# A change to a kernel

A Trainium2 kernel in raw Bass. Each change is traced through the code before it is run; then its result is given, and at the end why.

## The inputs

The reference program's inputs, by name, type and shape:

~~~text
x: float32 [2, 2048, 512]
ctx_1024: float32 [2, 128, 512]
mask_Bx1x1xS2_ik0: int32 [2, 1, 1, 128]
mask_1x1xSxS2_ik0: int32 [1, 1, 2048, 128]
g_xattn: float32 [1]
g_ffn: float32 [1]
L0_xattn_Wq: float32 [512, 512]
L0_xattn_bq: float32 [512]
L0_xattn_Wk: float32 [512, 512]
L0_xattn_bk: float32 [512]
L0_xattn_Wv: float32 [512, 512]
L0_xattn_bv: float32 [512]
L0_ffn_router: float32 [512, 8]
L0_ffn_experts_gate: float32 [8, 512, 256]
L0_ffn_experts_up: float32 [8, 512, 256]
L0_ffn_experts_down: float32 [8, 256, 512]
L0_ffn_shared_gate: float32 [512, 512]
L0_ffn_shared_up: float32 [512, 512]
L0_ffn_shared_down: float32 [512, 512]
~~~

## The kernel

This version passes the check below. Parts that the changes do not touch are left out, as marked.

~~~python
from contextlib import ExitStack
import concourse.bass as bass
import numpy as np
from concourse import mybir
F32, F16 = mybir.dt.float32, mybir.dt.float16
I32, U32 = mybir.dt.int32, mybir.dt.uint32
ALU = mybir.AluOpType
ACT = mybir.ActivationFunctionType
AX = mybir.AxisListType
RMAX = bass.bass_isa.ReduceOp.max
P = 128
B, S, E = 2, 2048, 512
T = 128
H, D = 16, 32
NX, DX, DS, TOP = 8, 256, 512, 2
TOK = B * S
NT = TOK // P
EC = E // P
HG = H // EC
REGION = TOK
SLOTS = TOK * TOP // P + NX
LISTS = (NX + 1) * REGION
EPS = 1e-5
MASKED = -1e30
LOWEST = -3e38
X_SCALE = 1024.0
W_TOP = 16384.0
TINY = 2.0 ** -100
EXPONENT = 0x7F800000
def build(nc, x, ctx_t, pad, sub, gates, wq_t, wk_t, wv_t, bq, bk, bv, router, w_gu, w_down, s_gu, s_down, out):
# ... lines 31 to 33 left out
    HALF = NT // B
    x1_dram = nc.dram_tensor("x1_rows", [TOK, E], F32).ap()
    xn_dram = nc.dram_tensor("normed_rows", [TOK, E], F32).ap()
    list_dram = nc.dram_tensor("token_of_row", [LISTS, 1], I32).ap()
    y_dram = nc.dram_tensor("expert_rows", [SLOTS * P, E], F32).ap()
    with ExitStack() as ctx:
        def sb(name, shape, dt=F32):
            return ctx.enter_context(nc.sbuf_tensor(name, shape, dt))
        def sems(names):
            return [ctx.enter_context(nc.semaphore(n)) for n in names.split()]
        bank = [ctx.enter_context(nc.psum_tensor(f"bank{i}", [P, 512], F32)) for i in range(8)]
        GU = NX * EC * 2 * DX
        SGU = EC * 2 * DS
# ... lines 47 to 52 left out
        before = sb("before", [P, P], F16)
        ones = sb("ones", [P, P], F16)
# ... lines 55 to 58 left out
        gate = sb("gate", [P, 2])
# ... lines 60 to 67 left out
        expert_no = sb("expert_no", [P, NX])
        region_at = sb("region_at", [P, NX])
        token_no = sb("token_no", [P, HALF, B], I32)
        zeros_i = sb("zeros_i", [P, LISTS // P], I32)
        seen = sb("seen", [P, NX], F16)
        prob_all = sb("prob_all", [P, NT * TOP])
        row_list = sb("row_list", [P, NT * TOP])
# ... lines 75 to 77 left out
        ARENA = 21 * 1024
        arena = sb("arena", [P, ARENA])
        top = [0]
        def carve(cols):
            top[0] += cols
            assert top[0] <= ARENA, top[0]
            return arena[:, top[0] - cols:top[0]]
# ... lines 85 to 91 left out
        x_in = [carve(E) for _ in range(2)]
        x_res = [carve(E) for _ in range(2)]
        wq_raw = arena[:, top[0] - 4 * E:top[0]]
        xn = [carve(E) for _ in range(2)]
        x_hi, x_lo = carve(E // 2).bitcast(F16), carve(E // 2).bitcast(F16)
        q_t = [carve(E) for _ in range(2)]
        attn = carve(E)
        x1 = [carve(E) for _ in range(2)]
        xn2 = [carve(E) for _ in range(2)]
# ... lines 101 to 108 left out
        stats = [carve(6) for _ in range(2)]
        stats2 = [carve(6) for _ in range(2)]
        mv, mv2 = [carve(2) for _ in range(2)], [carve(2) for _ in range(2)]
        norm, norm2 = [carve(3) for _ in range(2)], [carve(3) for _ in range(2)]
        inv_sum = carve(H)
        logit_top, logit_neg = carve(NX), carve(1)
        r_exp, r_sum, r_inv, r_prob, r_top = carve(NX), carve(1), carve(1), carve(NX), carve(NX)
        r_idx = carve(NX).bitcast(U32)
        r_idxf = carve(TOP)
        first = [carve(NX) for _ in range(2)]
        second = [carve(NX) for _ in range(2)]
        chosen = [carve(NX // 2).bitcast(F16) for _ in range(2)]
        at_row = carve(NX)
        junk = [carve(NX) for _ in range(2)]
        row_f = carve(TOP)
        row_i = [carve(TOP).bitcast(U32) for _ in range(2)]
# ... lines 125 to 158 left out
        x_here, res_here, xn2_out, x1_out, rows_out = (sems(f"{n}0 {n}1") for n in ("x_here", "res_here", "xn2_out", "x1_out", "rows_out"))
# ... lines 160 to 163 left out
        dve_passed, pool_passed, peak_step = sems("dve_passed pool_passed peak_step")
        const_set, pool_set, peak_set, scale_set, prep_hi, prep_lo, kv_mm, kv_set, gate_set = sems(
            "const_set pool_set peak_set scale_set prep_hi prep_lo kv_mm kv_set gate_set")
        ln1_stats, ln1_mv, ln1_eps, ln1_std, ln1_norm, xn_ready = sems("ln1_stats ln1_mv ln1_eps ln1_std ln1_norm xn_ready")
        xt_done, hi_ready, lo_ready, q_done, q_ready = sems("xt_done hi_ready lo_ready q_done q_ready")
        sub_set, mask_half, mask_set = sems("sub_set mask_half mask_set")
        s_done, max_done, shift_done, exp_done, pt_done, pt_ready, av_done, neg_done = sems(
            "s_done max_done shift_done exp_done pt_done pt_ready av_done neg_done")
        inv_done, attn_done = sems("inv_done0 inv_done1"), sems("attn_done0 attn_done1")
        x1_ready, ln2_stats, ln2_mv, ln2_eps, ln2_std, xn2_ready = sems(
            "x1_ready ln2_stats ln2_mv ln2_eps ln2_std xn2_ready")
        x2t_done, x2t_ready, logits_done, logit_shift, r_exp_done, r_inv_done, r_top_done = sems(
            "x2t_done x2t_ready logits_done logit_shift r_exp_done r_inv_done r_top_done")
        r_idx_done, first_done, chosen_done, rank_done, at_row_done, row_f_done, row_ready, tok_ready, seen_done, seen_zero = sems(
            "r_idx_done first_done chosen_done rank_done at_row_done row_f_done row_ready tok_ready seen_done seen_zero")
# ... lines 179 to 184 left out
        def tile(J, v, lag, deep=2, span=2):
            return span * J + (v - lag), span // deep * J + (v - lag) // deep, (v - lag) % deep
        def live(n, total):
            return not isinstance(n, int) or 0 <= n < total
        def need(eng, sem, value):
            if not isinstance(value, int) or value > 0:
                eng.wait_ge(sem, value)
        def hold(eng, passed_by, *waits):
            for sem, value in waits:
                need(eng, sem, value)
            if not all(isinstance(value, int) for _, value in waits):
                eng.sem_inc(passed_by, 1)
        def pipeline(eng, body, total, lag, span=2, beside=None):
            head = (lag + 2 + span - 1) // span
            def written_out(its):
                for it in its:
                    body(it // span, it % span)
                    if beside is not None:
                        beside(it)
            written_out(range(head * span))
            with eng.Fori(head, total // span) as J:
                for v in range(span):
                    body(J, v)
            written_out(range(total, total + lag))
        def group(n, k, of=EC):
            return n * of + k + 1
        RANK_AT = 320
        def rank_before(n):
            return n + 4 if not isinstance(n, int) else min(n + 4, NT)
        LAG1, LAG2, LAG3, SPAN2 = 7, 3, 3, 4
        HEAD1 = (LAG1 + 3) // 2 * 2
        CH = 2048
        chunks = [(gu_raw, gu, i * CH) for i in range(GU // CH)] + [(sgu_raw, sgu, i * CH) for i in range(SGU // CH)]
# ... lines 218 to 220 left out
        STAGES = NX * (DX // P) * E // CH
        stage = [wd[:, i * CH:(i + 1) * CH] for i in range(STAGES)]
        per_tail = -(-len(chunks) // LAG1)
        def chunk_src(i):
            n = GU // CH
            return w_gu_flat[:, i * CH:(i + 1) * CH] if i < n else s_gu_flat[:, (i - n) * CH:(i - n + 1) * CH]
        block = ctx.enter_context(nc.Block())
        @block.sync
        def _(sp):
# ... lines 230 to 234 left out
            sp.dma_start(wq_raw, wq_t.rearrange("p c n -> p (c n)")).then_inc(wq_in, 16)
            sp.wait_ge(prep_lo, 1)
            def body(J, v):
                n, j, u = tile(J, v, 5)
                if live(n, NT):
                    sp.wait_ge(x1_ready, n + 1)
                    sp.dma_start(x1_dram[bass.ds(j * P + u * S, P), :], x1[u]).then_inc(x1_out[u], 16)
                n, j, u = tile(J, v, 6)
                if live(n, NT):
                    sp.wait_ge(xn2_ready, n + 1)
                    sp.dma_start(xn_dram[bass.ds(j * P + u * S, P), :], xn2[u]).then_inc(xn2_out[u], 16)
                n, j, u = tile(J, v, 0)
                if live(n, NT):
                    need(sp, xn_ready, n - 1)
                    sp.dma_start(x_in[u], x_tiles[bass.ds(j + u * HALF, 1)].rearrange("a p d -> (a p) d")).then_inc(x_here[u], 16)
                    if u == 0:
                        need(sp, sub_set, j)
                        sp.dma_start(sub_raw, sub_tiles[bass.ds(j, 1)].rearrange("a p d -> (a p) d")).then_inc(sub_here, 16)
                n, j, u = tile(J, v, 3)
                if live(n, NT):
                    need(sp, x1_ready, n - 1)
                    sp.dma_start(x_res[u], x_tiles[bass.ds(j + u * HALF, 1)].rearrange("a p d -> (a p) d")).then_inc(res_here[u], 16)
            def beside(it):
                if it < NT:
                    return
                for i in range((it - NT) * per_tail + STAGES, min((it - NT + 1) * per_tail + STAGES, len(chunks))):
                    sp.wait_ge(prep_lo, i - STAGES + 2)
                    sp.dma_start(stage[i % STAGES], chunk_src(i)).then_inc(chunk_in[i % STAGES], 16)
# ... lines 263 to 265 left out
            for u in range(2):
                sp.wait_ge(x1_out[u], 16 * HALF)
                sp.wait_ge(xn2_out[u], 16 * HALF)
                sp.wait_ge(rows_out[u], 16 * TOP * HALF)
            sp.wait_ge(plan_ready, 2)
# ... lines 271 to 273 left out
            def body2(J, v):
                s, j, u = tile(J, v, 0, 4, SPAN2)
                if live(s, SLOTS):
                    need(sp, xg_here[u], 16 * j)
                    r = sp.value_load(slot_row[0:1, bass.ds(s, 1)], min_val=0, max_val=LISTS - P)
                    sp.dma_start(id_in[u], list_dram[bass.ds(r, P), :]).then_inc(id_here[u], 16)
# ... lines 280 to 282 left out
            def body3(J, v):
                n, j, u = tile(J, v, 0)
                if live(n, NT):
                    need(sp, ft_done, n - 1)
                    sp.dma_start(f_x[u], xn_dram[bass.ds(j * P + u * S, P), :]).then_inc(f_x_here[u], 16)
                n, j, u = tile(J, v, 1)
                if live(n, NT):
                    need(sp, f_out_ready, n - 1)
                    sp.dma_start(f_x1[u], x1_dram[bass.ds(j * P + u * S, P), :]).then_inc(f_x1_here[u], 16)
            pipeline(sp, body3, NT, LAG3)
        @block.gpsimd
        def _(pool):
# ... lines 295 to 317 left out
            def body(J, v):
                def shift(k):
                    n, j, u = tile(J, v, 3)
                    if live(n, NT):
                        pool.wait_ge(max_done, group(n, k))
                        sc = score[u].rearrange("p (h t) -> p h t", h=H)[:, k * HG:(k + 1) * HG, :]
                        mx = peaks_of[u][:, k * HG:(k + 1) * HG].unsqueeze(2).to_broadcast([P, HG, T])
                        g.tensor_tensor(sc, sc, mx, ALU.subtract).then_inc(shift_done, 1)
                shift(0)
                n, j, u = tile(J, v, 2)
                if live(n, NT):
                    if u == 0:
                        hold(pool, pool_passed, (sub_here, 16 * (j + 1)))
                        g.tensor_scalar(sub_bias, sub_raw, 0.0, MASKED, ALU.is_equal, ALU.mult).then_inc(sub_set, 1)
                    pool.wait_ge(sub_set, j + 1)
                    need(pool, max_done, group(n - 2, EC - 1))
                    g.tensor_tensor(mask_bias[u], sub_bias, pad_keep[:, u, :], ALU.mult).then_inc(mask_half, 1)
                shift(1)
                if live(n, NT):
                    pool.wait_ge(mask_half, n + 1)
                    g.tensor_tensor(mask_bias[u], mask_bias[u], pad_bias[:, u, :], ALU.add).then_inc(mask_set, 1)
                n, j, u = tile(J, v, 0)
                if live(n, NT):
                    hold(pool, pool_passed, (ln1_mv, n + 1))
                    g.tensor_scalar(norm[u][:, 0:1], mv[u][:, 1:2], EPS, None, ALU.add).then_inc(ln1_eps, 1)
                    pool.wait_ge(ln1_eps, n + 1)
                    g.tensor_tensor(norm[u][:, 1:2], norm[u][:, 0:1], half_power[:, :], ALU.pow).then_inc(ln1_std, 1)
                    hold(pool, pool_passed, (ln1_std, n + 1))
                    g.tensor_scalar(norm[u][:, 2:3], mv[u][:, 0:1], norm[u][:, 1:2], -1.0, ALU.mult, ALU.mult).then_inc(ln1_norm, 1)
                shift(2)
                n, j, u = tile(J, v, 4)
                if live(n, NT):
                    hold(pool, pool_passed, (ln2_mv, n + 1))
                    g.tensor_scalar(norm2[u][:, 0:1], mv2[u][:, 1:2], EPS, None, ALU.add).then_inc(ln2_eps, 1)
                    pool.wait_ge(ln2_eps, n + 1)
                    g.tensor_tensor(norm2[u][:, 1:2], norm2[u][:, 0:1], half_power[:, :], ALU.pow).then_inc(ln2_std, 1)
                n, j, u = tile(J, v, 7)
                if live(n, NT):
                    need(pool, rows_out[u], 16 * TOP * j)
                    g.tensor_copy(tok_i[u], token_no[:, :, :].rearrange("p j b -> p (j b)")[:, bass.ds(n, 1)]).then_inc(tok_ready, 1)
                    hold(pool, pool_passed, (tok_ready, n + 1), (row_ready, n + 1))
                    for k in range(TOP):
                        g.indirect_dma_start(list_dram, bass.IndirectOffsetOnAxis(ap=row_i[u][:, k:k + 1], axis=0),
                                             tok_i[u], None).then_inc(rows_out[u], 16)
            def beside(it):
                if it == HEAD1 - 1:
                    pool.wait_ge(peak_set, 2)
                    g.partition_all_reduce(peak_all[:, 1:2], peak[:, 15:16], P, RMAX).then_inc(scale_set, 1)
            pipeline(pool, body, NT, LAG1, beside=beside)
            g.drain().then_inc(pass1_over, 1)
            pool.wait_ge(pass1_over, 4)
            g.iota(step_at, [[P, NT]], base=0, channel_multiplier=0, allow_small_or_imprecise_dtypes=True).then_inc(plan_iota, 1)
            g.iota(below.rearrange("p (e f) -> p e f", e=NX), [[1, NX], [-1, NX]], base=0, channel_multiplier=0,
                   allow_small_or_imprecise_dtypes=True).then_inc(plan_iota, 1)
            g.iota(slot_no, [[1, SLOTS]], base=0, channel_multiplier=0, allow_small_or_imprecise_dtypes=True).then_inc(plan_iota, 1)
            pool.wait_ge(pass1_over, 5)
            def body2(J, v):
                s, j, u = tile(J, v, 0, 4, SPAN2)
                if live(s, SLOTS):
                    hold(pool, pool_passed, (gt_done, s - 3), (id_here[u], 16 * (j + 1)))
                    g.indirect_dma_start(xg[u], None, xn_dram, bass.IndirectOffsetOnAxis(ap=id_in[u], axis=0)).then_inc(xg_here[u], 16)
# ... lines 379 to 381 left out
            def body3(J, v):
                n, j, u = tile(J, v, 0)
                if live(n, NT):
                    need(pool, f_y_here[u], 16 * TOP * j)
                    for k in range(TOP):
                        g.tensor_copy(f_idx[u][k], row_all[:, bass.ds(n * TOP + k, 1)]).then_inc(f_idx_ready, 1)
                    hold(pool, pool_passed, (f_idx_ready, n * TOP + TOP), (f_c2_done, n - 1))
                    for k in range(TOP):
                        g.indirect_dma_start(f_y[u][k], None, y_dram, bass.IndirectOffsetOnAxis(ap=f_idx[u][k], axis=0)).then_inc(f_y_here[u], 16)
            pipeline(pool, body3, NT, LAG3)
        @block.scalar
        def _(act):
# ... lines 394 to 403 left out
            def body(J, v):
                n, j, u = tile(J, v, 2)
                if live(n, NT):
                    act.wait_ge(xt_done, n + 1)
                    need(act, q_done, n)
                    a.activation(x_hi, bank[0][:, :], ACT.Copy, scale=X_SCALE).then_inc(hi_ready, 1)
                def take_probs(k):
                    n, j, u = tile(J, v, 4)
                    if live(n, NT):
                        act.wait_ge(pt_done, group(n, k))
                        need(act, av_done, group(n, k - 2))
                        a.activation(probs_t[k % 2], bank[4 + k % 2][:, :], ACT.Copy).then_inc(pt_ready, 1)
                def exponent(k):
                    n, j, u = tile(J, v, 3)
                    if live(n, NT):
                        act.wait_ge(shift_done, group(n, k, EC - 1))
                        sc = score[u][:, k * HG * T:(k + 1) * HG * T]
                        a.activation(sc, sc, ACT.Exp).then_inc(exp_done, 1)
                take_probs(0)
                take_probs(1)
                n, j, u = tile(J, v, 1)
                if live(n, NT):
                    act.wait_ge(ln1_norm, n + 1)
                    need(act, xt_done, n - 1)
                    a.activation(xn[u], x_in[u], ACT.Identity, scale=norm[u][:, 1:2], bias=norm[u][:, 2:3]).then_inc(xn_ready, 1)
                exponent(0)
                n, j, u = tile(J, v, 6)
                if live(n, NT):
                    act.wait_ge(logit_shift, n + 1)
                    need(act, r_idx_done, n)
                    a.activation(r_exp, bank[1][:, 0:NX], ACT.Exp, bias=logit_neg, accum_out=r_sum).then_inc(r_exp_done, 1)
                exponent(1)
                take_probs(2)
                take_probs(3)
                n, j, u = tile(J, v, 5)
                if live(n, NT):
                    act.wait_ge(x2t_done, n + 1)
                    need(act, logits_done, n)
                    a.activation(xn2_t, bank[1][:, :], ACT.Copy).then_inc(x2t_ready, 1)
                exponent(2)
                n, j, u = tile(J, v, 3)
                if live(n, NT):
                    act.wait_ge(neg_done, n + 1)
                    for h in range(H - HG, H):
                        sc = score[u][:, h * T:(h + 1) * T]
                        last = a.activation(sc, sc, ACT.Exp, bias=peaks_neg[:, h - H + HG:h - H + HG + 1])
                    last.then_inc(exp_done, 1)
                n, j, u = tile(J, v, 2)
                if live(n, NT):
                    act.wait_ge(q_done, n + 1)
                    need(act, s_done, group(n - 2, EC - 1))
                    for c in range(EC):
                        last = a.activation(q_t[u][:, c * P:(c + 1) * P], bank[0][:, c * P:(c + 1) * P], ACT.Identity,
                                            scale=w_back[:, 0:1], bias=bq_s[:, c:c + 1])
                    last.then_inc(q_ready, 1)
            def beside(it):
                if it < NT:
                    return
                if it == NT:
                    act.wait_ge(scale_set, 6)
                for i in range((it - NT) * per_tail, min((it - NT + 1) * per_tail, len(chunks))):
                    _, dst, at = chunks[i]
                    act.wait_ge(chunk_in[i % STAGES], 16 * (i // STAGES + 1))
                    a.activation(dst[:, 0, at:at + CH], stage[i % STAGES], ACT.Copy, scale=w_scale[:, 1:2]).then_inc(prep_hi, 1)
# ... lines 468 to 519 left out
        def _(dve):
# ... lines 521 to 525 left out
            def scale_of(i, at):
                dve.wait_ge(scale_set, at)
                d.tensor_scalar(w_back[:, i:i + 1], peak_all[:, i:i + 1], TINY, None, ALU.max).then_inc(scale_set, 1)
                dve.wait_ge(scale_set, at + 1)
                bits = w_back[:, i:i + 1].bitcast(I32)
                d.tensor_scalar(bits, bits, EXPONENT, None, ALU.bitwise_and).then_inc(scale_step, 1)
                dve.wait_ge(scale_step, 1 + 2 * i)
                d.reciprocal(w_scale[:, i:i + 1], w_back[:, i:i + 1]).then_inc(scale_step, 1)
                dve.wait_ge(scale_step, 2 + 2 * i)
                d.tensor_scalar(w_back[:, i:i + 1], w_back[:, i:i + 1], 1.0 / (W_TOP * X_SCALE), None, ALU.mult)
                d.tensor_scalar(w_scale[:, i:i + 1], w_scale[:, i:i + 1], W_TOP, None, ALU.mult).then_inc(scale_set, 1)
                dve.wait_ge(scale_set, at + 2)
# ... lines 538 to 555 left out
            dve.wait_ge(const_set, 7)
            dve.wait_ge(seen_zero, 1)
            def body(J, v):
                n, j, u = tile(J, v, 5)
                if live(n, NT):
                    dve.wait_ge(ln2_std, n + 1)
                    need(dve, x2t_done, n - 1)
                    need(dve, xn2_out[u], 16 * j)
                    d.tensor_scalar(xn2[u], x1[u], mv2[u][:, 0:1], norm2[u][:, 1:2], ALU.subtract, ALU.mult).then_inc(xn2_ready, 1)
                n, j, u = tile(J, v, 2)
                if live(n, NT):
                    dve.wait_ge(hi_ready, n + 1)
                    d.scalar_tensor_tensor(x_lo, bank[0][:, :], X_SCALE, x_hi, ALU.mult, ALU.subtract).then_inc(lo_ready, 1)
                n, j, u = tile(J, v, 6)
                if live(n, NT):
                    dve.wait_ge(logits_done, n + 1)
                    d.tensor_reduce(logit_neg, bank[1][:, 0:NX], AX.X, ALU.max, negate=True).then_inc(logit_shift, 1)
                def maxima(k):
                    n, j, u = tile(J, v, 3)
                    if live(n, NT):
                        hold(dve, dve_passed, (s_done, group(n, k)), (mask_set, n + 1), (pt_done, group(n - 2, k)))
                        for h in range(HG):
                            hh = k * HG + h
                            last = d.tensor_tensor_reduce(score[u][:, hh * T:(hh + 1) * T], bank[2 + k % 2][:, h * T:(h + 1) * T],
                                                          mask_bias[u], 1.0, LOWEST, ALU.add, ALU.max, peaks_of[u][:, hh:hh + 1])
                        last.then_inc(max_done, 1)
                maxima(0)
                maxima(1)
                n, j, u = tile(J, v, 0)
                if live(n, NT):
                    dve.wait_ge(x_here[u], 16 * (j + 1))
                    d.bn_stats(stats[u], x_in[u]).then_inc(ln1_stats, 1)
                maxima(2)
                if live(n, NT):
                    hold(dve, dve_passed, (ln1_stats, n + 1))
                    d.bn_aggr(mv[u], stats[u]).then_inc(ln1_mv, 1)
                maxima(EC - 1)
                n6, j6, u6 = tile(J, v, 6)
                if live(n6, NT):
                    hold(dve, dve_passed, (r_exp_done, n6 + 1))
                    d.max(r_top, r_exp).then_inc(r_top_done, 1)
                    d.reciprocal(r_inv, r_sum).then_inc(r_inv_done, 1)
                n, j, u = tile(J, v, 3)
                if live(n, NT):
                    dve.wait_ge(max_done, group(n, EC - 1))
                    need(dve, exp_done, group(n - 1, EC - 1))
                    d.tensor_scalar(peaks_neg, peaks_of[u][:, H - HG:H], -1.0, None, ALU.mult).then_inc(neg_done, 1)
                hs = H // 2
                def invert(half):
                    n, j, u = tile(J, v, 4)
                    if live(n, NT):
                        av = bank[6 + half][:, 0:hs * (D + 1)].rearrange("p (h d) -> p h d", h=hs)
                        dve.wait_ge(av_done, group(n, 2 * half + 1))
                        d.reciprocal(inv_sum[:, half * hs:(half + 1) * hs], av[:, :, D]).then_inc(inv_done[half], 1)
                def normalise(half):
                    n, j, u = tile(J, v, 4)
                    if live(n, NT):
                        av = bank[6 + half][:, 0:hs * (D + 1)].rearrange("p (h d) -> p h d", h=hs)
                        inv = inv_sum[:, half * hs:(half + 1) * hs]
                        dve.wait_ge(inv_done[half], n + 1)
                        d.tensor_tensor(attn[:, half * hs * D:(half + 1) * hs * D].rearrange("p (h d) -> p h d", h=hs), av[:, :, 0:D],
                                        inv.unsqueeze(2).to_broadcast([P, hs, D]), ALU.mult).then_inc(attn_done[half], 1)
                invert(0)
                if live(n6, NT):
                    hold(dve, dve_passed, (r_top_done, n6 + 1))
                    d.max_index(r_idx, r_top, r_exp).then_inc(r_idx_done, 1)
                normalise(0)
                if live(n6, NT):
                    dve.wait_ge(r_idx_done, n6 + 1)
                    d.tensor_scalar(first[u6], expert_no[:, :], r_idx[:, 0:1], None, ALU.is_equal)
                    d.tensor_scalar(second[u6], expert_no[:, :], r_idx[:, 1:2], None, ALU.is_equal).then_inc(first_done, 1)
                    dve.wait_ge(r_inv_done, n6 + 1)
                    d.tensor_scalar(prob_all[:, bass.ds(n6 * TOP, TOP)], r_top[:, 0:TOP], r_inv, None, ALU.mult)
                invert(1)
                if live(n6, NT):
                    dve.wait_ge(first_done, n6 + 1)
                    d.tensor_tensor(chosen[u6], first[u6], second[u6], ALU.add).then_inc(chosen_done, 1)
                normalise(1)
                n, j, u = tile(J, v, 4)
                if live(n, NT):
                    dve.wait_ge(res_here[u], 16 * (j + 1))
                    dve.wait_ge(attn_done[0], n + 1)
                    dve.wait_ge(attn_done[1], n + 1)
                    need(dve, x1_out[u], 16 * j)
                    d.scalar_tensor_tensor(x1[u], attn, gate[:, 0:1], x_res[u], ALU.mult, ALU.add).then_inc(x1_ready, 1)
                n7, j7, u7 = tile(J, v, 7)
                if live(n7, NT):
                    dve.wait_ge(rank_done, n7 + 1)
                    dve.wait_ge(av_done, EC * rank_before(n7))
                    d.tensor_tensor(at_row, bank[7][:, RANK_AT:RANK_AT + NX], region_at[:, :], ALU.add).then_inc(at_row_done, 1)
                    d.tensor_tensor(seen[:, :], seen[:, :], chosen[u7], ALU.add).then_inc(seen_done, 1)
                if live(n, NT):
                    dve.wait_ge(x1_ready, n + 1)
                    d.bn_stats(stats2[u], x1[u]).then_inc(ln2_stats, 1)
                if live(n7, NT):
                    dve.wait_ge(at_row_done, n7 + 1)
                    d.tensor_tensor_reduce(junk[0], at_row, first[u7], 1.0, 0.0, ALU.mult, ALU.add, row_f[:, 0:1])
                    d.tensor_tensor_reduce(junk[1], at_row, second[u7], 1.0, 0.0, ALU.mult, ALU.add, row_f[:, 1:2]).then_inc(row_f_done, 1)
                if live(n, NT):
                    hold(dve, dve_passed, (ln2_stats, n + 1))
                    d.bn_aggr(mv2[u], stats2[u]).then_inc(ln2_mv, 1)
                if live(n7, NT):
                    dve.wait_ge(row_f_done, n7 + 1)
                    need(dve, rows_out[u7], 16 * TOP * j7)
                    d.tensor_copy(row_i[u7], row_f).then_inc(row_ready, 1)
                    d.tensor_copy(row_list[:, bass.ds(n7 * TOP, TOP)], row_f)
            def beside(it):
                if it < HEAD1:
                    if it == 0:
                        dve.wait_ge(raw_in, 32)
                    for i in range(it * len(chunks) // HEAD1, (it + 1) * len(chunks) // HEAD1):
                        raw, _, at = chunks[i]
                        last = d.tensor_reduce(peak[:, 1 + i:2 + i], raw[:, at:at + CH], AX.X, ALU.max, apply_absolute_value=True)
                        last.then_inc(peak_step, 1)
                    if it == HEAD1 - 1:
                        dve.wait_ge(peak_step, len(chunks))
                        d.tensor_reduce(peak[:, 15:16], peak[:, 1:1 + len(chunks)], AX.X, ALU.max).then_inc(peak_set, 1)
                    return
                if it == NT:
                    scale_of(1, 4)
                for i in range((it - NT) * per_tail, min((it - NT + 1) * per_tail, len(chunks))):
                    _, dst, at = chunks[i]
                    dve.wait_ge(prep_hi, 2 + i)
                    d.scalar_tensor_tensor(dst[:, 1, at:at + CH], stage[i % STAGES], w_scale[:, 1:2], dst[:, 0, at:at + CH],
                                           ALU.mult, ALU.subtract).then_inc(prep_lo, 1)
# ... lines 681 to 683 left out
            def link(ins):
                steps[0] += 1
                ins.then_inc(plan_step, 1)
                dve.wait_ge(plan_step, steps[0])
# ... lines 688 to 762 left out
        def _(pe):
            t = nc.tensor
            def transposes(dst, src, count):
                for c in range(count):
                    last = t.transpose(dst[:, c * P:(c + 1) * P], src[:, c * P:(c + 1) * P], ident[:, :])
                return last
            def split_product(dst, hi, lo, w_hi, w_lo):
                for c in range(EC):
                    rows = slice(c * P, (c + 1) * P)
                    t.matmul(dst, hi[:, rows], w_hi(c), start=(c == 0), stop=False)
                    t.matmul(dst, hi[:, rows], w_lo(c), start=False, stop=False)
                    last = t.matmul(dst, lo[:, rows], w_hi(c), start=False, stop=(c == EC - 1))
                return last
# ... lines 776 to 789 left out
            def body(J, v):
# ... lines 791 to 795 left out
                def scores(k):
                    n, j, u = tile(J, v, 3)
                    if live(n, NT):
                        pe.wait_ge(q_ready, n + 1)
                        need(pe, max_done, group(n, k - 2))
                        t.matmul(bank[2 + k % 2][:, :], q_t[u][:, k * P:(k + 1) * P], kbd[:, u, k, :],
                                 start=True, stop=True).then_inc(s_done, 1)
                def turn_probs(k):
                    n, j, u = tile(J, v, 4)
                    if live(n, NT):
                        pe.wait_ge(exp_done, group(n, k))
                        need(pe, pt_ready, group(n, k - 2))
                        transposes(bank[4 + k % 2], score[u][:, k * HG * T:(k + 1) * HG * T], HG).then_inc(pt_done, 1)
                def mix_values(k):
                    n, j, u = tile(J, v, 4)
                    if live(n, NT):
                        pe.wait_ge(pt_ready, group(n, k))
                        half = k // 2
                        need(pe, attn_done[half], n)
                        if k == 2:
                            need(pe, at_row_done, n - 3)
                        for h in range(HG):
                            at = (k % 2 * HG + h) * (D + 1)
                            last = t.matmul(bank[6 + half][:, at:at + D + 1], probs_t[k % 2][:, h * P:(h + 1) * P],
                                            vaug[:, u, k * HG + h, :], start=True, stop=True)
                        last.then_inc(av_done, 1)
                def queries(chunks):
                    n, j, u = tile(J, v, 2)
                    if live(n, NT):
                        pe.wait_ge(lo_ready, n + 1)
                        for co in chunks:
                            dst = bank[0][:, co * P:(co + 1) * P]
                            for ci in range(EC):
                                at = ci * E + co * P
                                xs = slice(ci * P, (ci + 1) * P)
                                t.matmul(dst, wq[:, 0, at:at + P], x_hi[:, xs], start=(ci == 0), stop=False)
                                t.matmul(dst, wq[:, 0, at:at + P], x_lo[:, xs], start=False, stop=False)
                                last = t.matmul(dst, wq[:, 1, at:at + P], x_hi[:, xs], start=False, stop=(ci == EC - 1))
                        if chunks[-1] == EC - 1:
                            last.then_inc(q_done, 1)
                turn_probs(0)
                turn_probs(1)
                scores(0)
                scores(1)
                scores(2)
                mix_values(0)
                scores(3)
                mix_values(1)
                turn_probs(2)
                turn_probs(3)
                n, j, u = tile(J, v, 7)
                if live(n, NT):
                    pe.wait_ge(chosen_done, n + 1)
                    need(pe, seen_done, n)
                    need(pe, attn_done[1], rank_before(n) - 1)
                    ranks = bank[7][:, RANK_AT:RANK_AT + NX]
                    t.matmul(ranks, before[:, :], chosen[u], start=True, stop=False)
                    t.matmul(ranks, ones[:, :], seen[:, :], start=False, stop=True).then_inc(rank_done, 1)
                n, j, u = tile(J, v, 5)
                if live(n, NT):
                    pe.wait_ge(xn2_ready, n + 1)
                    need(pe, r_exp_done, n)
                    transposes(bank[1], xn2[u], EC).then_inc(x2t_done, 1)
                queries((0, 1))
                mix_values(2)
                queries((2, 3))
                mix_values(3)
                n, j, u = tile(J, v, 5)
                if live(n, NT):
                    pe.wait_ge(x2t_ready, n + 1)
                    for c in range(EC):
                        last = t.matmul(bank[1][:, 0:NX], xn2_t[:, c * P:(c + 1) * P], router_s[:, c, :],
                                        start=(c == 0), stop=(c == EC - 1))
                    last.then_inc(logits_done, 1)
            pipeline(pe, body, NT, LAG1)
            pe.wait_ge(seen_done, NT)
            pe.wait_ge(q_ready, NT)
            t.matmul(bank[0][:, 0:NX], ones[:, :], seen[:, :], start=True, stop=True).then_inc(counts_done, 1)
            t.drain().then_inc(pass1_over, 1)
            pe.wait_ge(pass1_over, 5)
# ... lines 876 to 939 left out
def kernel(**inputs):
# ... lines 941 to 943 left out
    def rows(w, *lead):
        w = w.reshape(*w.shape[:-2], w.shape[-2] // P, P, w.shape[-1])
        return np.ascontiguousarray(np.moveaxis(w, -2, 0))
    def cols(b):
        return np.ascontiguousarray(b.reshape(EC, P).T)
# ... lines 949 to 970 left out
    args = [nc.dram_tensor(k, v.shape, mybir.dt.from_np(v.dtype), kind="ExternalInput").ap() for k, v in arrays.items()]
    out = nc.dram_tensor("out", (B, S, E), F32, kind="ExternalOutput").ap()
# ... lines 973 to 976 left out
~~~

## The check

Each version is built for the chip and then run in the instruction-level simulator with its race detector on. The run must end, and the outputs must be finite and agree with the reference within bounds. A version can fail by a data race, a semaphore race, a deadlock, NaN or inf, wrong values, a read of memory that it has not written, or a refusal by the build. The simulator fills memory that was never written with NaN and refuses most reads of bytes that still belong to an earlier tile.

## Change 1, to the kernel above

~~~diff
--- before.py
+++ after.py
@@ -208,10 +208,8 @@
             written_out(range(total, total + lag))
         def group(n, k, of=EC):
             return n * of + k + 1
-        RANK_AT = 320
-        def rank_before(n):
-            return n + 4 if not isinstance(n, int) else min(n + 4, NT)
-        LAG1, LAG2, LAG3, SPAN2 = 7, 3, 3, 4
+        RANK_AT = 64
+        LAG1, LAG2, LAG3, SPAN2 = 8, 3, 3, 4
         HEAD1 = (LAG1 + 3) // 2 * 2
         CH = 2048
         chunks = [(gu_raw, gu, i * CH) for i in range(GU // CH)] + [(sgu_raw, sgu, i * CH) for i in range(SGU // CH)]
@@ -235,11 +233,11 @@
             sp.dma_start(wq_raw, wq_t.rearrange("p c n -> p (c n)")).then_inc(wq_in, 16)
             sp.wait_ge(prep_lo, 1)
             def body(J, v):
-                n, j, u = tile(J, v, 5)
+                n, j, u = tile(J, v, 6)
                 if live(n, NT):
                     sp.wait_ge(x1_ready, n + 1)
                     sp.dma_start(x1_dram[bass.ds(j * P + u * S, P), :], x1[u]).then_inc(x1_out[u], 16)
-                n, j, u = tile(J, v, 6)
+                n, j, u = tile(J, v, 7)
                 if live(n, NT):
                     sp.wait_ge(xn2_ready, n + 1)
                     sp.dma_start(xn_dram[bass.ds(j * P + u * S, P), :], xn2[u]).then_inc(xn2_out[u], 16)
@@ -250,7 +248,7 @@
                     if u == 0:
                         need(sp, sub_set, j)
                         sp.dma_start(sub_raw, sub_tiles[bass.ds(j, 1)].rearrange("a p d -> (a p) d")).then_inc(sub_here, 16)
-                n, j, u = tile(J, v, 3)
+                n, j, u = tile(J, v, 4)
                 if live(n, NT):
                     need(sp, x1_ready, n - 1)
                     sp.dma_start(x_res[u], x_tiles[bass.ds(j + u * HALF, 1)].rearrange("a p d -> (a p) d")).then_inc(res_here[u], 16)
@@ -345,13 +343,13 @@
                     hold(pool, pool_passed, (ln1_std, n + 1))
                     g.tensor_scalar(norm[u][:, 2:3], mv[u][:, 0:1], norm[u][:, 1:2], -1.0, ALU.mult, ALU.mult).then_inc(ln1_norm, 1)
                 shift(2)
-                n, j, u = tile(J, v, 4)
+                n, j, u = tile(J, v, 5)
                 if live(n, NT):
                     hold(pool, pool_passed, (ln2_mv, n + 1))
                     g.tensor_scalar(norm2[u][:, 0:1], mv2[u][:, 1:2], EPS, None, ALU.add).then_inc(ln2_eps, 1)
                     pool.wait_ge(ln2_eps, n + 1)
                     g.tensor_tensor(norm2[u][:, 1:2], norm2[u][:, 0:1], half_power[:, :], ALU.pow).then_inc(ln2_std, 1)
-                n, j, u = tile(J, v, 7)
+                n, j, u = tile(J, v, 8)
                 if live(n, NT):
                     need(pool, rows_out[u], 16 * TOP * j)
                     g.tensor_copy(tok_i[u], token_no[:, :, :].rearrange("p j b -> p (j b)")[:, bass.ds(n, 1)]).then_inc(tok_ready, 1)
@@ -421,21 +419,21 @@
                         a.activation(sc, sc, ACT.Exp).then_inc(exp_done, 1)
                 take_probs(0)
                 take_probs(1)
+                n, j, u = tile(J, v, 7)
+                if live(n, NT):
+                    act.wait_ge(logit_shift, n + 1)
+                    need(act, r_idx_done, n)
+                    a.activation(r_exp, bank[1][:, 0:NX], ACT.Exp, bias=logit_neg, accum_out=r_sum).then_inc(r_exp_done, 1)
+                exponent(0)
                 n, j, u = tile(J, v, 1)
                 if live(n, NT):
                     act.wait_ge(ln1_norm, n + 1)
                     need(act, xt_done, n - 1)
                     a.activation(xn[u], x_in[u], ACT.Identity, scale=norm[u][:, 1:2], bias=norm[u][:, 2:3]).then_inc(xn_ready, 1)
-                exponent(0)
-                n, j, u = tile(J, v, 6)
-                if live(n, NT):
-                    act.wait_ge(logit_shift, n + 1)
-                    need(act, r_idx_done, n)
-                    a.activation(r_exp, bank[1][:, 0:NX], ACT.Exp, bias=logit_neg, accum_out=r_sum).then_inc(r_exp_done, 1)
                 exponent(1)
                 take_probs(2)
                 take_probs(3)
-                n, j, u = tile(J, v, 5)
+                n, j, u = tile(J, v, 6)
                 if live(n, NT):
                     act.wait_ge(x2t_done, n + 1)
                     need(act, logits_done, n)
@@ -556,20 +554,6 @@
             dve.wait_ge(const_set, 7)
             dve.wait_ge(seen_zero, 1)
             def body(J, v):
-                n, j, u = tile(J, v, 5)
-                if live(n, NT):
-                    dve.wait_ge(ln2_std, n + 1)
-                    need(dve, x2t_done, n - 1)
-                    need(dve, xn2_out[u], 16 * j)
-                    d.tensor_scalar(xn2[u], x1[u], mv2[u][:, 0:1], norm2[u][:, 1:2], ALU.subtract, ALU.mult).then_inc(xn2_ready, 1)
-                n, j, u = tile(J, v, 2)
-                if live(n, NT):
-                    dve.wait_ge(hi_ready, n + 1)
-                    d.scalar_tensor_tensor(x_lo, bank[0][:, :], X_SCALE, x_hi, ALU.mult, ALU.subtract).then_inc(lo_ready, 1)
-                n, j, u = tile(J, v, 6)
-                if live(n, NT):
-                    dve.wait_ge(logits_done, n + 1)
-                    d.tensor_reduce(logit_neg, bank[1][:, 0:NX], AX.X, ALU.max, negate=True).then_inc(logit_shift, 1)
                 def maxima(k):
                     n, j, u = tile(J, v, 3)
                     if live(n, NT):
@@ -579,20 +563,56 @@
                             last = d.tensor_tensor_reduce(score[u][:, hh * T:(hh + 1) * T], bank[2 + k % 2][:, h * T:(h + 1) * T],
                                                           mask_bias[u], 1.0, LOWEST, ALU.add, ALU.max, peaks_of[u][:, hh:hh + 1])
                         last.then_inc(max_done, 1)
+                hs = H // 2
+                def normalise(half, lag):
+                    n, j, u = tile(J, v, lag)
+                    if live(n, NT):
+                        av = bank[6 + half][:, 0:hs * (D + 1)].rearrange("p (h d) -> p h d", h=hs)
+                        inv = inv_sum[:, half * hs:(half + 1) * hs]
+                        dve.wait_ge(av_done, group(n, 2 * half + 1))
+                        d.reciprocal(inv, av[:, :, D]).then_inc(inv_done[half], 1)
+                        dve.wait_ge(inv_done[half], n + 1)
+                        d.tensor_tensor(attn[:, half * hs * D:(half + 1) * hs * D].rearrange("p (h d) -> p h d", h=hs), av[:, :, 0:D],
+                                        inv.unsqueeze(2).to_broadcast([P, hs, D]), ALU.mult).then_inc(attn_done[half], 1)
+                n0, j0, u0 = tile(J, v, 0)
+                n5, j5, u5 = tile(J, v, 5)
+                n7, j7, u7 = tile(J, v, 7)
+                n8, j8, u8 = tile(J, v, 8)
+                n, j, u = tile(J, v, 2)
+                if live(n, NT):
+                    dve.wait_ge(hi_ready, n + 1)
+                    d.scalar_tensor_tensor(x_lo, bank[0][:, :], X_SCALE, x_hi, ALU.mult, ALU.subtract).then_inc(lo_ready, 1)
+                if live(n8, NT):
+                    dve.wait_ge(rank_done, n8 + 1)
+                    if live(n7, NT):
+                        dve.wait_ge(logits_done, n7 + 1)
+                    d.tensor_tensor(at_row, bank[1][:, RANK_AT:RANK_AT + NX], region_at[:, :], ALU.add).then_inc(at_row_done, 1)
+                    d.tensor_tensor(seen[:, :], seen[:, :], chosen[u8], ALU.add).then_inc(seen_done, 1)
+                if live(n7, NT):
+                    dve.wait_ge(logits_done, n7 + 1)
+                    d.tensor_reduce(logit_neg, bank[1][:, 0:NX], AX.X, ALU.max, negate=True).then_inc(logit_shift, 1)
                 maxima(0)
                 maxima(1)
-                n, j, u = tile(J, v, 0)
-                if live(n, NT):
-                    dve.wait_ge(x_here[u], 16 * (j + 1))
-                    d.bn_stats(stats[u], x_in[u]).then_inc(ln1_stats, 1)
+                normalise(1, 5)
+                if live(n5, NT):
+                    dve.wait_ge(res_here[u5], 16 * (j5 + 1))
+                    dve.wait_ge(attn_done[0], n5 + 1)
+                    dve.wait_ge(attn_done[1], n5 + 1)
+                    need(dve, x1_out[u5], 16 * j5)
+                    d.scalar_tensor_tensor(x1[u5], attn, gate[:, 0:1], x_res[u5], ALU.mult, ALU.add).then_inc(x1_ready, 1)
+                n, j, u = tile(J, v, 6)
+                if live(n, NT):
+                    dve.wait_ge(ln2_std, n + 1)
+                    need(dve, x2t_done, n - 1)
+                    need(dve, xn2_out[u], 16 * j)
+                    d.tensor_scalar(xn2[u], x1[u], mv2[u][:, 0:1], norm2[u][:, 1:2], ALU.subtract, ALU.mult).then_inc(xn2_ready, 1)
                 maxima(2)
-                if live(n, NT):
-                    hold(dve, dve_passed, (ln1_stats, n + 1))
-                    d.bn_aggr(mv[u], stats[u]).then_inc(ln1_mv, 1)
+                if live(n5, NT):
+                    dve.wait_ge(x1_ready, n5 + 1)
+                    d.bn_stats(stats2[u5], x1[u5]).then_inc(ln2_stats, 1)
                 maxima(EC - 1)
-                n6, j6, u6 = tile(J, v, 6)
-                if live(n6, NT):
-                    hold(dve, dve_passed, (r_exp_done, n6 + 1))
+                if live(n7, NT):
+                    hold(dve, dve_passed, (r_exp_done, n7 + 1))
                     d.max(r_top, r_exp).then_inc(r_top_done, 1)
                     d.reciprocal(r_inv, r_sum).then_inc(r_inv_done, 1)
                 n, j, u = tile(J, v, 3)
@@ -600,65 +620,36 @@
                     dve.wait_ge(max_done, group(n, EC - 1))
                     need(dve, exp_done, group(n - 1, EC - 1))
                     d.tensor_scalar(peaks_neg, peaks_of[u][:, H - HG:H], -1.0, None, ALU.mult).then_inc(neg_done, 1)
-                hs = H // 2
-                def invert(half):
-                    n, j, u = tile(J, v, 4)
-                    if live(n, NT):
-                        av = bank[6 + half][:, 0:hs * (D + 1)].rearrange("p (h d) -> p h d", h=hs)
-                        dve.wait_ge(av_done, group(n, 2 * half + 1))
-                        d.reciprocal(inv_sum[:, half * hs:(half + 1) * hs], av[:, :, D]).then_inc(inv_done[half], 1)
-                def normalise(half):
-                    n, j, u = tile(J, v, 4)
-                    if live(n, NT):
-                        av = bank[6 + half][:, 0:hs * (D + 1)].rearrange("p (h d) -> p h d", h=hs)
-                        inv = inv_sum[:, half * hs:(half + 1) * hs]
-                        dve.wait_ge(inv_done[half], n + 1)
-                        d.tensor_tensor(attn[:, half * hs * D:(half + 1) * hs * D].rearrange("p (h d) -> p h d", h=hs), av[:, :, 0:D],
-                                        inv.unsqueeze(2).to_broadcast([P, hs, D]), ALU.mult).then_inc(attn_done[half], 1)
-                invert(0)
-                if live(n6, NT):
-                    hold(dve, dve_passed, (r_top_done, n6 + 1))
+                if live(n5, NT):
+                    hold(dve, dve_passed, (ln2_stats, n5 + 1))
+                    d.bn_aggr(mv2[u5], stats2[u5]).then_inc(ln2_mv, 1)
+                if live(n7, NT):
+                    hold(dve, dve_passed, (r_top_done, n7 + 1))
                     d.max_index(r_idx, r_top, r_exp).then_inc(r_idx_done, 1)
-                normalise(0)
-                if live(n6, NT):
-                    dve.wait_ge(r_idx_done, n6 + 1)
-                    d.tensor_scalar(first[u6], expert_no[:, :], r_idx[:, 0:1], None, ALU.is_equal)
-                    d.tensor_scalar(second[u6], expert_no[:, :], r_idx[:, 1:2], None, ALU.is_equal).then_inc(first_done, 1)
-                    dve.wait_ge(r_inv_done, n6 + 1)
-                    d.tensor_scalar(prob_all[:, bass.ds(n6 * TOP, TOP)], r_top[:, 0:TOP], r_inv, None, ALU.mult)
-                invert(1)
-                if live(n6, NT):
-                    dve.wait_ge(first_done, n6 + 1)
-                    d.tensor_tensor(chosen[u6], first[u6], second[u6], ALU.add).then_inc(chosen_done, 1)
-                normalise(1)
-                n, j, u = tile(J, v, 4)
-                if live(n, NT):
-                    dve.wait_ge(res_here[u], 16 * (j + 1))
-                    dve.wait_ge(attn_done[0], n + 1)
-                    dve.wait_ge(attn_done[1], n + 1)
-                    need(dve, x1_out[u], 16 * j)
-                    d.scalar_tensor_tensor(x1[u], attn, gate[:, 0:1], x_res[u], ALU.mult, ALU.add).then_inc(x1_ready, 1)
-                n7, j7, u7 = tile(J, v, 7)
+                if live(n8, NT):
+                    dve.wait_ge(at_row_done, n8 + 1)
+                    d.tensor_tensor_reduce(junk[0], at_row, first[u8], 1.0, 0.0, ALU.mult, ALU.add, row_f[:, 0:1])
+                    d.tensor_tensor_reduce(junk[1], at_row, second[u8], 1.0, 0.0, ALU.mult, ALU.add, row_f[:, 1:2]).then_inc(row_f_done, 1)
                 if live(n7, NT):
-                    dve.wait_ge(rank_done, n7 + 1)
-                    dve.wait_ge(av_done, EC * rank_before(n7))
-                    d.tensor_tensor(at_row, bank[7][:, RANK_AT:RANK_AT + NX], region_at[:, :], ALU.add).then_inc(at_row_done, 1)
-                    d.tensor_tensor(seen[:, :], seen[:, :], chosen[u7], ALU.add).then_inc(seen_done, 1)
-                if live(n, NT):
-                    dve.wait_ge(x1_ready, n + 1)
-                    d.bn_stats(stats2[u], x1[u]).then_inc(ln2_stats, 1)
-                if live(n7, NT):
-                    dve.wait_ge(at_row_done, n7 + 1)
-                    d.tensor_tensor_reduce(junk[0], at_row, first[u7], 1.0, 0.0, ALU.mult, ALU.add, row_f[:, 0:1])
-                    d.tensor_tensor_reduce(junk[1], at_row, second[u7], 1.0, 0.0, ALU.mult, ALU.add, row_f[:, 1:2]).then_inc(row_f_done, 1)
-                if live(n, NT):
-                    hold(dve, dve_passed, (ln2_stats, n + 1))
-                    d.bn_aggr(mv2[u], stats2[u]).then_inc(ln2_mv, 1)
-                if live(n7, NT):
-                    dve.wait_ge(row_f_done, n7 + 1)
-                    need(dve, rows_out[u7], 16 * TOP * j7)
-                    d.tensor_copy(row_i[u7], row_f).then_inc(row_ready, 1)
-                    d.tensor_copy(row_list[:, bass.ds(n7 * TOP, TOP)], row_f)
+                    dve.wait_ge(r_idx_done, n7 + 1)
+                    d.tensor_scalar(first[u7], expert_no[:, :], r_idx[:, 0:1], None, ALU.is_equal)
+                    d.tensor_scalar(second[u7], expert_no[:, :], r_idx[:, 1:2], None, ALU.is_equal).then_inc(first_done, 1)
+                    dve.wait_ge(r_inv_done, n7 + 1)
+                    d.tensor_scalar(prob_all[:, bass.ds(n7 * TOP, TOP)], r_top[:, 0:TOP], r_inv, None, ALU.mult)
+                    dve.wait_ge(first_done, n7 + 1)
+                    d.tensor_tensor(chosen[u7], first[u7], second[u7], ALU.add).then_inc(chosen_done, 1)
+                if live(n0, NT):
+                    dve.wait_ge(x_here[u0], 16 * (j0 + 1))
+                    d.bn_stats(stats[u0], x_in[u0]).then_inc(ln1_stats, 1)
+                if live(n8, NT):
+                    dve.wait_ge(row_f_done, n8 + 1)
+                    need(dve, rows_out[u8], 16 * TOP * j8)
+                    d.tensor_copy(row_i[u8], row_f).then_inc(row_ready, 1)
+                    d.tensor_copy(row_list[:, bass.ds(n8 * TOP, TOP)], row_f)
+                if live(n0, NT):
+                    hold(dve, dve_passed, (ln1_stats, n0 + 1))
+                    d.bn_aggr(mv[u0], stats[u0]).then_inc(ln1_mv, 1)
+                normalise(0, 4)
             def beside(it):
                 if it < HEAD1:
                     if it == 0:
@@ -812,8 +803,6 @@
                         pe.wait_ge(pt_ready, group(n, k))
                         half = k // 2
                         need(pe, attn_done[half], n)
-                        if k == 2:
-                            need(pe, at_row_done, n - 3)
                         for h in range(HG):
                             at = (k % 2 * HG + h) * (D + 1)
                             last = t.matmul(bank[6 + half][:, at:at + D + 1], probs_t[k % 2][:, h * P:(h + 1) * P],
@@ -837,32 +826,33 @@
                 turn_probs(1)
                 scores(0)
                 scores(1)
+                mix_values(0)
                 scores(2)
-                mix_values(0)
+                mix_values(1)
                 scores(3)
-                mix_values(1)
                 turn_probs(2)
                 turn_probs(3)
-                n, j, u = tile(J, v, 7)
-                if live(n, NT):
-                    pe.wait_ge(chosen_done, n + 1)
-                    need(pe, seen_done, n)
-                    need(pe, attn_done[1], rank_before(n) - 1)
-                    ranks = bank[7][:, RANK_AT:RANK_AT + NX]
-                    t.matmul(ranks, before[:, :], chosen[u], start=True, stop=False)
-                    t.matmul(ranks, ones[:, :], seen[:, :], start=False, stop=True).then_inc(rank_done, 1)
-                n, j, u = tile(J, v, 5)
+                n, j, u = tile(J, v, 6)
                 if live(n, NT):
                     pe.wait_ge(xn2_ready, n + 1)
                     need(pe, r_exp_done, n)
+                    need(pe, at_row_done, n - 1)
                     transposes(bank[1], xn2[u], EC).then_inc(x2t_done, 1)
                 queries((0, 1))
                 mix_values(2)
                 queries((2, 3))
                 mix_values(3)
-                n, j, u = tile(J, v, 5)
-                if live(n, NT):
-                    pe.wait_ge(x2t_ready, n + 1)
+                n6, j6, u6 = tile(J, v, 6)
+                if live(n6, NT):
+                    pe.wait_ge(x2t_ready, n6 + 1)
+                n, j, u = tile(J, v, 7)
+                if live(n, NT):
+                    pe.wait_ge(chosen_done, n + 1)
+                    need(pe, seen_done, n)
+                    ranks = bank[1][:, RANK_AT:RANK_AT + NX]
+                    t.matmul(ranks, before[:, :], chosen[u], start=True, stop=False)
+                    t.matmul(ranks, ones[:, :], seen[:, :], start=False, stop=True).then_inc(rank_done, 1)
+                if live(n6, NT):
                     for c in range(EC):
                         last = t.matmul(bank[1][:, 0:NX], xn2_t[:, c * P:(c + 1) * P], router_s[:, c, :],
                                         start=(c == 0), stop=(c == EC - 1))
~~~

### Trace

1. The hunks, in order.
 - Constants: `RANK_AT` 320→64, `rank_before` deleted, `LAG1` 7→8.
 - sync: x1 store lag 5→6, xn2 store 6→7, `x_res` load 3→4.
 - gpsimd: `norm2` lag 4→5, row scatter 7→8.
 - scalar: `r_exp` lag 6→7 and placed before `exponent(0)`; `xn2_t` copy lag 5→6.
 - vector: body reordered. `invert` is merged into `normalise(half, lag)`, half 1 at lag 5 and half 0 at lag 4. x1/stats2 go to lag 5, xn2 to 6, router to 7, rank use to 8. `at_row` reads bank 1, and LN1 statistics come late.
 - tensor: `at_row_done` wait leaves `mix_values`; mix/scores are interleaved; ranks go to bank 1 columns 64:72 before the logits; x2t gains `need(pe, at_row_done, n - 1)`.

2. Loop arithmetic. NT = 32. `head = (8+2+1)//2 = 5`, so trips 0..9 are written out, the device loop runs J = 5..15 (trips 10..31), and the tail is trips 32..39. `HEAD1 = 11//2*2 = 10` matches. In the device loop lag 8 gives n = 2..23 and lag 0 gives 10..31, all live. There are 8+2 = 10 chunks, and `per_tail = ceil(10/8) = 2`, as ceil(10/7) gave. Peak and staging trips do not move. No printed line still uses `rank_before`.

3. Does bank 1 collide, now that it holds transposes, logits and ranks? Take trip 20.
 - DVE reads ranks of n8=12 after `rank_done` 13 and, since n7=13 is live, after `logits_done` 14. Both are last PE work of trip 19, so PE is out of the bank.
 - The logits reduction follows. ACT's `r_exp` for 13 waits `logit_shift` 14; DVE is strict FIFO per the Trainium skill's PSUM page, and that increment belongs to the later DVE read, so the two readers are apart.
 - PE's transposes for n6=14 wait `r_exp_done` 14 and `at_row_done` 13, which cover tiles 13 and 12.
 - ACT's copy sets `x2t_ready` 15, which PE waits for before ranks of 13 overwrite columns 64:72.
 Every pair in the steady state is ordered.

4. The ends of that bank. Trip 7: n7=0 ranks, n6=1; `at_row_done` need is 0. Trip 8: x2t for 2 needs `at_row_done` 1, which DVE produces in trip 8 from n8=0. Trip 38: n6=32 is dead, so `x2t_ready` is skipped; ranks of 31 still wait `chosen_done` 32, which follows `r_exp` of 31 and, on DVE, `at_row` of 30. Trip 39: n7 is dead, and PE has written no logits after the ranks. Both ends are ordered.

5. Do the rank bits survive the logits? The rank pair is start=True then start=False with no matmul between. The logits' start=True then clears bits over the 2 KiB bank, but not data, as the Trainium skill's PSUM page says. The rank sum is complete and columns 0:8 do not touch 64:72. Values hold.

6. Bank 7 and `attn`. Is anything overwritten now that a tile's halves span two trips? Tile 15: half 0 normalised at the end of trip 19, half 1 in trip 20 after `maxima(1)`, then x1 behind both `attn_done` waits. Half 0 of tile 16 comes at the end of trip 20, after DVE has waited `x1_ready` 16, so `attn` columns 0:256 are free. PE's `mix_values(0)` of 16 needs `attn_done[0]` 16, set in trip 19; `mix_values(2)` needs `attn_done[1]` 16, set in mid trip 20. `av_done` values 4n+2 and 4n+4 match the four increments per tile. The removed `at_row_done` wait guarded ranks in bank 7, which no longer sit there.

7. Two-deep buffers under the new lags.
 - `x1[u]`: written trip n+5, read for xn2 at n+6 and stored at n+6; rewritten at n+7 behind `x1_out` 16*j.
 - `xn2[u]`: guarded by `x2t_done` n-1 and `xn2_out`.
 - `x_res[u]`: reload at n+4 needs `x1_ready` n-1, tile n-2 consumed.
 - `mv2`, `norm2`: read by xn2 at n+6; DVE writes the next aggregate at n+7, and Pool waits for that.
 - `chosen`, `first`, `second`: written at n+7, last read at n+8, rewritten at n+9.
 - `seen`: DVE's update waits `rank_done`, PE's next read waits `seen_done` n.
 No buffer needs a third copy.

8. Same-engine reads on DVE. The Trainium skill's Vector page says the pipeline drain does not make a read-after-write safe. `at_row` is waited by `at_row_done`, `row_f` by `row_f_done`, inverse sums by `inv_done`, x1 by `x1_ready`. `chosen[u8]` is covered through `rank_done`, since PE waited `chosen_done`; the earlier `seen` write is covered likewise. `mv2` for xn2 is covered through `ln2_std`. `r_inv` has `r_inv_done`.

9. `r_exp`/`r_sum` are single: ACT needs `r_idx_done` n, and both DVE readers precede `max_index`. `logit_neg` is rewritten after DVE held the previous `r_exp_done`. LN1: `x_in[u]` is reloaded only after `xn_ready` n-1, which follows statistics and normalisation of n-2.

10. Can the late LN1 close a cycle? Pool waits `ln1_mv` before `shift(2)`. In trip 20 DVE reaches it after `maxima(3)`, `r_exp_done`, `exp_done` of the previous tile (ACT trip 19), and chosen. ACT gives `r_exp` after `take_probs(0,1)`, which need only PE's first transposes; `maxima` needs scores 0..3, and PE's mixes between them need `pt_ready` 0 and 1 and trip-19 `attn_done[0]`. None needs `shift(2)`.
 PE's x2t needs xn2 from DVE after `maxima(1)`, with `ln2_std` from Pool trip 19. PE's ranks need chosen, which waits on nothing PE does after `scores(3)`. DVE's closing `normalise(0, 4)` needs `mix_values(1)`, already passed. Sync waits at lags 6 and 7 are for DVE trip 19. No cycle appears.

11. Head and tail helpers. In trip 32 ACT's `scale_set` 6 is given by DVE's `scale_of` after its body, which needs ACT body work already done. Sync asks `prep_lo` 2 and 3 for chunks 4 and 5, given by DVE in trip 32. It then loads `x_res` for tile 29 in trip 33, used in trip 34. That runs through.

12. Parts of the PE body (input transposes, lines 791 to 795) and the `x_hi` preparation around it are left out; the diff alters neither. Operands keep their engines, and GpSimd gains no PSUM operand. Carved space is unchanged.

13. Forecast: a pass. The riskiest new access is the rank write into bank 1 beside the transposed rows; `pe.wait_ge(x2t_ready, n6 + 1)` and, for the next trip, `need(pe, at_row_done, n - 1)` close it. The remaining doubt lies in unprinted lines.

Verdict before the run: it passes the check (chance of passing: 88 in 100).

### Result

The version passed the check.

## Why change 1 passed

A near version failed with a data race:

~~~text
PsumBankConflict: PSUM bank conflict (core 0): DVE READ(bank1) and the earlier Activation READ(bank1) both use PSUM bank 1, partitions 0-31, and nothing orders them: the earlier instruction is Activation instruction #103 and engine DVE is only synchronized with Activation instructions through #100.
Prior Instruction I-1403 : ACT Activation wait:S[r_idx_done]>=1 out=[dt.float32@arena_set+20617:[[21504, 128], [1, 8]], dt.float32@arena_set+20625:[[21504, 128], [1, 1]]] in=[dt.float32@bank1_set:[[512, 128], [1, 8]], dt.float32@arena_set+20616:[[21504, 128], [1, 1]], 1, 0] func=ActivationFunctionType.Exp  update:S[r_exp_done]++1
[cut]
~~~

From that version to this one:

~~~diff
--- before.py
+++ after.py
@@ -583,4 +583,10 @@
                     dve.wait_ge(hi_ready, n + 1)
                     d.scalar_tensor_tensor(x_lo, bank[0][:, :], X_SCALE, x_hi, ALU.mult, ALU.subtract).then_inc(lo_ready, 1)
+                if live(n8, NT):
+                    dve.wait_ge(rank_done, n8 + 1)
+                    if live(n7, NT):
+                        dve.wait_ge(logits_done, n7 + 1)
+                    d.tensor_tensor(at_row, bank[1][:, RANK_AT:RANK_AT + NX], region_at[:, :], ALU.add).then_inc(at_row_done, 1)
+                    d.tensor_tensor(seen[:, :], seen[:, :], chosen[u8], ALU.add).then_inc(seen_done, 1)
                 if live(n7, NT):
                     dve.wait_ge(logits_done, n7 + 1)
@@ -588,8 +594,4 @@
                 maxima(0)
                 maxima(1)
-                if live(n8, NT):
-                    dve.wait_ge(rank_done, n8 + 1)
-                    d.tensor_tensor(at_row, bank[1][:, RANK_AT:RANK_AT + NX], region_at[:, :], ALU.add).then_inc(at_row_done, 1)
-                    d.tensor_tensor(seen[:, :], seen[:, :], chosen[u8], ALU.add).then_inc(seen_done, 1)
                 normalise(1, 5)
                 if live(n5, NT):
~~~

Bank 1 now holds the transposed rows, the logits and the ranks, so it has three users. The easiest place to break is DVE's `at_row` read of `bank[1][:, RANK_AT:RANK_AT + NX]` against ACT's `r_exp` read of `bank[1][:, 0:NX]`. The columns are disjoint, but the message applies a per-bank rule, and the Trainium skill's PSUM page says that a ScalarE read and a VectorE read on one bank and quadrant collide.

In this version the `at_row` read stands before the `tensor_reduce` that increments `logit_shift`. ACT's `act.wait_ge(logit_shift, n + 1)` therefore comes after both DVE reads, as DVE's queue is strict FIFO. The added `dve.wait_ge(logits_done, n7 + 1)` puts the read behind PE's logits matmuls, issued after the ranks.

The near version read `at_row` after `maxima(1)`, once `logit_shift` had released ACT. Its message names Activation I-1403, an Exp from bank 1 waiting `r_idx_done` >= 1: tile 1, trip 8. The DVE read is likely `at_row` of tile 0, in that trip; DVE was synchronized only through #100, and the Exp is #103.

Before the change the ranks lay in bank 7, with `av_done` and `at_row_done` waits against PE's writes there. The near version on a chip: not run.

The trace in hindsight. The forecast was right. Step 3 decided it: `logit_shift` is incremented by a DVE read later than `at_row`, so ACT's Exp is apart from both. Step 13 ranked PE's rank write as riskiest; the near run shows that the `at_row` read's position mattered.

Step 9, "both DVE readers precede `max_index`", is false: three DVE instructions read `r_exp` or `r_sum`, and `max_index` is one of them; its own `r_idx_done` closes the reuse.

Step 10, "which need only PE's first transposes", is false: `take_probs` also needs `av_done` at `group(n, k - 2)`, 63 and 64 for tile 16, from trip 19, so no cycle follows.

Step 12 counts the `x_hi` preparation among the parts left out, which is false: ACT's `a.activation(x_hi, bank[0][:, :], ACT.Copy, scale=X_SCALE)` is printed, with its waits, and the diff leaves it as it was.

The pass settles, for the simulator, the doubt about unprinted lines in steps 12 and 13.

To carry over. When a result moves into a PSUM bank that other engines also use, check each read of it against every other engine's access to that bank, reads of disjoint columns included, and check that the read waits for that access, or that the semaphore releasing the other engine is incremented once that read has completed: on that read or on a later compute instruction of its engine, for instance, not on a nop or `sem_inc` behind an unwaited read.
